# A change to a kernel

A Trainium2 kernel in raw Bass for eight cores. Each change is traced through the code before it is run; then its result is given, and at the end why.

## The inputs

The reference program's inputs, by name, type and shape, before any split over the cores:

~~~text
x: float32 [16, 128, 1024]
ctx_4096: float32 [16, 128, 1024]
L0_xattn_Wq: float32 [1024, 1024]
L0_xattn_bq: float32 [1024]
L0_xattn_Wk: float32 [1024, 256]
L0_xattn_bk: float32 [256]
L0_xattn_Wv: float32 [1024, 256]
L0_xattn_bv: float32 [256]
L0_xattn_Wo: float32 [1024, 1024]
L0_xattn_bo: float32 [1024]
L0_ffn_kernel: bool [1024, 1024]
L0_ffn_scale: float32 []
~~~

## The kernel

This version passes the check below. Parts that the changes do not touch are left out, as marked.

~~~python
import concourse.bass as bass
from concourse import mybir
F32 = mybir.dt.float32
F32R = mybir.dt.float32r
F16 = mybir.dt.float16
ALU = mybir.AluOpType
ACT = mybir.ActivationFunctionType
AX = mybir.AxisListType.X
N_CORES = 8
N_BATCH = 16
NB = N_BATCH // N_CORES
P = 128
D = 1024
KC = D // P
TOK = NB * P
HD = 32
NKV = 8
G = 4
U4 = P // HD
J = NKV // U4
KV = NKV * HD
HI, LO = 0, 1
TERMS = ((HI, HI), (HI, LO), (LO, HI))
EPS = 1e-5
SOFTMAX_SCALE = float(HD) ** -0.5
P_EXC = 0.8
N_EXC = round(D * P_EXC)
INHIBIT = -4.0
FFN_UP = 256.0
HALF = D // 2
KVX = TOK + 2 * KV
AHEAD = 3
RAW = 6
PR = 4
N_COLS = J * G + J + KV + 1
KB = 1024
WQ_PAIRS = KC // 2
KVX_CUT = TOK + KV
C_BK, C_BV, C_SCALE = J * G, J * G + J, J * G + J + KV
WQ0_AFTER = (6, 7, 7, 7)
def raw_order():
    order = []
    for k in range(KC):
        order += [("kvx", k, 0, KVX_CUT), ("kvx", k, KVX_CUT, KVX)] if k == 0 else [("kvx", k, 0, KVX)]
        order += [("wq", 0, pair) for pair in range(WQ_PAIRS) if WQ0_AFTER[pair] == k]
    order += [("wq", 1, pair) for pair in range(WQ_PAIRS)] + [("wo", k) for k in range(KC)]
    return order
RAW_CHUNKS = raw_order()
C_WQ1 = RAW_CHUNKS.index(("wq", 1, 0))
C_WO = RAW_CHUNKS.index(("wo", 0))
GROUPS = tuple((b, j) for j in range(J) for b in range(NB))
UNITS = tuple((b, j, g) for b, j in GROUPS for g in range(G))
N_UNIT = len(UNITS)
FFN_COLS = (((0, HALF), (HALF, D)), ((0, HALF), (HALF, D - P), (D - P, D)))
FFN_FIRST = (0, len(FFN_COLS[0]))
N_WARM = 24
SP_STEPS = (
    ("load_x", 0), ("load_raw", 0), ("load_raw", 1), ("load_raw", 2), ("load_raw", 3), ("load_raw", 4),
    ("load_raw", 5), ("load_x", 1), ("load_raw", 6), ("load_raw", 7), ("load_raw", 9), ("load_cols",),
    ("load_raw", 8), ("load_raw", 10), ("load_raw", 11), ("load_raw", 12), ("load_raw", 13), ("load_raw", 14),
    ("load_raw", 15), ("load_raw", 16), ("load_raw", 17), ("load_raw", 18), ("load_bo",), ("load_raw", 19),
    ("load_raw", 20), ("load_raw", 21), ("load_raw", 22), ("load_raw", 23), ("load_raw", 24), ("load_x2", 0),
    ("load_x2", 1), ("store", 0, 0), ("store", 0, 1), ("store", 1, 0), ("store", 1, 1), ("store", 1, 2),)
POOL_STEPS = (
    ("inv_std", 0), ("split_lo", 4, 0, 1), ("split_lo", 5, 0, 1), ("inv_std", 1), ("split_lo", 9, 0, 1),
    ("split_lo", 8, 0, 2), ("scale_consts",), ("split_lo", 12, 1, 2), ("split_lo", 13, 0, 2),
    ("split_lo", 14, 0, 1), ("split_lo", 15, 1, 2), ("split_lo", 16, 0, 1), ("normalise", 0),
    ("split_lo", 18, 0, 2), ("normalise", 1), ("split_lo", 18, 1, 2), ("normalise", 2), ("normalise", 3),
    ("normalise", 4), ("normalise", 5), ("split_lo", 17, 1, 2), ("normalise", 6), ("split_lo", 19, 1, 2),
    ("load_ffn",), ("normalise", 7), ("normalise", 8), ("split_lo", 20, 0, 2), ("normalise", 9),
    ("normalise", 10), ("split_lo", 20, 1, 2), ("split_lo", 21, 0, 2), ("normalise", 11), ("normalise", 12),
    ("normalise", 13), ("split_lo", 23, 1, 2), ("normalise", 14), ("normalise", 15), ("split_lo", 24, 0, 2),
    ("add_bo", 0), ("split_lo", 24, 1, 2), ("add_bo", 1), ("inv_std", 2), ("inv_std", 3),)
ACT_STEPS = (
    ("split_hi", 0), ("split_hi", 1), ("split_hi", 2), ("split_hi", 3), ("split_hi", 4), ("split_hi", 5),
    ("split_hi", 6), ("split_hi", 7), ("xt_out", 0), ("split_hi", 9), ("split_hi", 8), ("xt_out", 1),
    ("split_hi", 10), ("k_out", 0), ("split_hi", 12), ("split_hi", 11), ("k_out", 1), ("split_hi", 13),
    ("split_hi", 14), ("split_hi", 15), ("q_out", 0, 0), ("q_out", 0, 1), ("split_hi", 16), ("q_out", 0, 2),
    ("split_hi", 17), ("q_out", 0, 3), ("split_hi", 18), ("exps", 0), ("exps", 1), ("q_out", 1, 0), ("exps", 2),
    ("q_out", 1, 1), ("split_hi", 20), ("exps", 3), ("exps", 4), ("exps", 5), ("exps", 6), ("split_hi", 19),
    ("q_out", 1, 2), ("exps", 7), ("y_out", 0), ("exps", 8), ("q_out", 1, 3), ("split_hi", 21), ("pt_out", 5),
    ("exps", 9), ("exps", 10), ("exps", 11), ("exps", 12), ("y_out", 1), ("split_hi", 24), ("exps", 13),
    ("exps", 14), ("split_hi", 22), ("split_hi", 23), ("y_out", 2), ("exps", 15), ("pt_out", 14),
    ("pt_out", 15), ("y_out", 3), ("x2t_out", 0), ("x2t_out", 1),)
DVE_STEPS = (
    ("x_stats", 0), ("split_lo", 0, 0, 1), ("split_lo", 1, 0, 1), ("split_lo", 2, 0, 1), ("x_norm", 0),
    ("split_lo", 3, 0, 1), ("x_stats", 1), ("split_lo", 6, 0, 1), ("split_lo", 7, 0, 1), ("x_norm", 1),
    ("xt_out", 0), ("xt_out", 1), ("split_lo", 8, 1, 2), ("split_lo", 10, 1, 2), ("split_lo", 10, 0, 2),
    ("k_copy", 0), ("split_lo", 11, 0, 2), ("split_lo", 12, 0, 2), ("split_lo", 11, 1, 2),
    ("split_lo", 13, 1, 2), ("k_out", 0), ("q_out", 0, 0), ("k_out", 1), ("q_out", 0, 1),
    ("split_lo", 15, 0, 2), ("v_out", 0), ("q_out", 0, 2), ("row_max", 0), ("v_out", 1), ("q_out", 0, 3),
    ("row_max", 1), ("row_max", 2), ("recip", 0), ("q_out", 1, 0), ("k_copy", 1), ("recip", 1), ("row_max", 3),
    ("q_out", 1, 1), ("pt_out", 0), ("recip", 2), ("row_max", 4), ("row_max", 5), ("recip", 3), ("row_max", 6),
    ("pt_out", 1), ("recip", 4), ("pt_out", 2), ("recip", 5), ("split_lo", 17, 0, 2), ("pt_out", 3),
    ("recip", 6), ("row_max", 7), ("pt_out", 4), ("row_max", 8), ("recip", 7), ("q_out", 1, 2), ("y_out", 0),
    ("split_lo", 19, 0, 2), ("q_out", 1, 3), ("recip", 8), ("row_max", 9), ("row_max", 10), ("pt_out", 6),
    ("row_max", 11), ("recip", 9), ("pt_out", 7), ("recip", 10), ("row_max", 12), ("row_max", 13),
    ("recip", 11), ("pt_out", 8), ("recip", 12), ("row_max", 14), ("pt_out", 9), ("y_out", 1), ("pt_out", 10),
    ("recip", 13), ("split_lo", 21, 1, 2), ("pt_out", 11), ("row_max", 15), ("recip", 14),
    ("split_lo", 22, 1, 2), ("split_lo", 22, 0, 2), ("pt_out", 12), ("y_out", 2), ("recip", 15),
    ("split_lo", 23, 0, 2), ("pt_out", 13), ("x2_out", 0, 0), ("y_out", 3), ("x2_out", 0, 1), ("x2_stats", 0),
    ("x2_norm", 0), ("x2t_out", 0), ("x2_out", 1, 0), ("x2_out", 1, 1), ("x2_stats", 1), ("ffn_out", 0, 0),
    ("x2_norm", 1), ("x2t_out", 1), ("ffn_out", 0, 1), ("ffn_out", 1, 0), ("ffn_out", 1, 1), ("ffn_out", 1, 2),)
PE_STEPS = (
    ("kv_chunk", 0), ("kv_chunk", 1), ("transpose_x", 0), ("kv_chunk", 2), ("kv_chunk", 3), ("kv_chunk", 4),
    ("kv_chunk", 5), ("kv_chunk", 6), ("transpose_x", 1), ("kv_chunk", 7), ("q_steps", 0, 0, 0, 1),
    ("q_steps", 0, 2, 0, 1), ("q_steps", 0, 1, 0, 1), ("q_steps", 0, 0, 1, 2), ("q_steps", 0, 2, 1, 2),
    ("q_steps", 0, 3, 0, 1), ("q_steps", 0, 2, 2, 3), ("q_steps", 0, 0, 2, 3), ("q_steps", 0, 3, 1, 2),
    ("q_steps", 0, 2, 3, 4), ("q_steps", 0, 1, 1, 2), ("q_steps", 0, 3, 2, 3), ("q_steps", 0, 1, 2, 3),
# ... lines 110 to 132 left out
def nth(table, *step):
    at = table.index(step)
    return sum(other[0] == step[0] for other in table[:at + 1])
PT_BY_ACT = tuple(step[1] for step in ACT_STEPS if step[0] == "pt_out")
def wait(engine, semaphore, count):
    if count > 0:
        engine.wait_ge(semaphore, count)
def attention_ffn(nc, kvx, x, wq, cols, wo, bo, ffn_w, out):
    base = (nc.sbuf_base + 31) // 32 * 32
    R_KVX = base
    R_WQ0 = R_KVX + KC * 2 * KVX * 4
    R_WQ1 = R_WQ0 + 32 * KB
    R_XT = R_WQ1 + 32 * KB
    R_QY = R_XT + 16 * KB
    R_KPK = R_QY + 16 * KB
    R_X = R_KPK + 16 * KB
    R_PT = R_X + 8 * KB
    R_RAW = R_PT + 8 * KB
    R_END = R_RAW + RAW * 4 * KB
    def at(name, shape, dtype, offset):
        return nc.alloc_sbuf_tensor_at(name, shape, dtype, offset=offset)
    cursor = [R_END]
    def const(name, shape, dtype):
        size = 4
        for s in shape[1:]:
            size *= s
        t = at(name, shape, dtype, cursor[0])
        cursor[0] += (size + 31) // 32 * 32
        return t
# ... lines 162 to 164 left out
    qy = at("qy", [P, J, G, 2, TOK], F32R, R_QY)
    kpk = [at(f"kpk{j}", [P, NB, 2, 2, 2, P], F32R, R_KPK + j * 8 * KB) for j in range(J)]
# ... lines 167 to 171 left out
    WO_A = 5
# ... lines 173 to 180 left out
    ident = const("ident", [P, P], F32)
    cols_s = const("cols_s", [P, N_COLS], F32)
# ... lines 183 to 187 left out
    ve = const("ve", [P, 1], F32)
    rstd = [const(f"rstd{i}", [P, 1], F32) for i in range(2)]
    bq_d = const("bq_d", [P, J * G], F32)
    rstd_q = [const(f"rstd_q{i}", [P, 1], F32) for i in range(2)]
    rstd_inh = [const(f"rstd_inh{i}", [P, 1], F32) for i in range(2)]
    nb = [const(f"nb{i}", [P, U4], F32) for i in range(AHEAD)]
    sums = [const(f"sums{i}", [P, U4], F32) for i in range(2)]
    rsum = [const(f"rsum{i}", [P, U4], F32) for i in range(2)]
    assert cursor[0] <= nc.sbuf_usable_end, (cursor[0], nc.sbuf_usable_end)
    bank = [nc.alloc_psum_tensor(f"bank{i}", [P, HALF], F32) for i in range(8)]
    k_bank, v_bank, x_t = bank[0:2], bank[2:4], bank[6:8]
    q_bank = [bank[4:8], [bank[4], bank[5], bank[4], bank[5]]]
    score, prob_t, y_bank = bank[0:3], [bank[3], bank[6]], bank[7]
# ... lines 201 to 203 left out
    def sem(name):
        return nc.alloc_semaphore(name)
    kvx_loaded = [sem(f"kvx_loaded{i}") for i in range(KC + 1)]
    raw_loaded = [sem(f"raw_loaded{i}") for i in range(RAW)]
    x_loaded = [sem(f"x_loaded{b}") for b in range(NB)]
    x2_loaded = [sem(f"x2_loaded{b}") for b in range(NB)]
    out_stored = [sem(f"out_stored{b}") for b in range(NB)]
    const_loaded, bo_loaded, ffn_loaded = sem("const_loaded"), sem("bo_loaded"), sem("ffn_loaded")
    const_made, k_zeroed = sem("const_made"), sem("k_zeroed")
    raw_hi, raw_lo_dve, raw_lo_pool = sem("raw_hi"), sem("raw_lo_dve"), sem("raw_lo_pool")
    kv_done, k_hi, k_ready, v_ready = sem("kv_done"), sem("k_hi"), sem("k_ready"), sem("v_ready")
    k_low = sem("k_low")
    ln_stat, ln_var, ln_ve, ln_rstd, ln_scale = (
        sem("ln_stat"), sem("ln_var"), sem("ln_ve"), sem("ln_rstd"), sem("ln_scale"))
    xn_ready, xt_done, xt_hi, xt_ready = sem("xn_ready"), sem("xt_done"), sem("xt_hi"), sem("xt_ready")
    q_done, q_hi, q_ready = sem("q_done"), sem("q_hi"), sem("q_ready")
    qk_done, neg_max_ready = sem("qk_done"), sem("neg_max_ready")
    exp_done, rsum_ready, prob_ready = sem("exp_done"), sem("rsum_ready"), sem("prob_ready")
    tp_done, pv_done = sem("tp_done"), sem("pv_done")
    pt_ready_dve, pt_ready_act = sem("pt_ready_dve"), sem("pt_ready_act")
    y_hi, y_ready = sem("y_hi"), sem("y_ready")
    xbo_ready, o_done, x2_ready = sem("xbo_ready"), sem("o_done"), sem("x2_ready")
    xn2_ready, x2t_done, x2t_hi, x2t_ready = (
        sem("xn2_ready"), sem("x2t_done"), sem("x2t_hi"), sem("x2t_ready"))
    ffn_done, out_ready = sem("ffn_done"), sem("out_ready")
    N_CONST_MADE = 6
    def raw_part(i, part):
        chunk = RAW_CHUNKS[i]
        if chunk[0] == "kvx":
            _, k, c0, c1 = chunk
            return kvx_s[:, k, part, c0:c1], kvx_raw[k][:, c0:c1]
        slot = raw[slot_use(i) % RAW]
        if chunk[0] == "wq":
            _, j, pair = chunk
            return wq_s[j][:, pair, part, :, :].rearrange("p k c -> p (k c)"), slot[:, :]
        return wo_part(chunk[1], part), slot[:, :]
    def slot_use(i):
        return sum(c[0] != "kvx" for c in RAW_CHUNKS[:i])
    def kvx_count(i):
        return sum(c[0] == "kvx" for c in RAW_CHUNKS[:i])
    def slot_chunk(u):
        return [i for i, c in enumerate(RAW_CHUNKS) if c[0] != "kvx"][u]
    def wo_part(k, part):
        return wo_a[:, k, part, :] if k < WO_A else wo_b[:, k - WO_A, part, :]
    def lo_count(table, i, part):
        pieces = [step for step in table if step[0] == "split_lo"]
        return max((n + 1 for n, (_, chunk, h, halves) in enumerate(pieces)
                    if chunk == i and (part is None or halves == 1 or h == part)), default=0)
    def wait_split(engine, *chunks, part=None):
        wait(engine, raw_lo_pool, max(lo_count(POOL_STEPS, i, part) for i in chunks))
        wait(engine, raw_lo_dve, max(lo_count(DVE_STEPS, i, part) for i in chunks))
    def wait_pt(engine, units):
        by_act = sum(n < units for n in PT_BY_ACT)
        wait(engine, pt_ready_dve, units - by_act)
        wait(engine, pt_ready_act, by_act)
    def half(tile):
        return slice(tile * 2 * HD, (tile + 1) * 2 * HD), slice((1 - tile) * 2 * HD, (2 - tile) * 2 * HD)
    def k_block(u, j, part):
        return kpk[j][u * HD:(u + 1) * HD, :, u // 2, part, u % 2, :]
    def q_count(j, g):
        return j * G + g + 1
    block = nc.Block()
    with block:
        @block.sync
        def _(sp):
            def load_x(b):
                sp.dma_start(x_raw[b][:, :], x[b * P:(b + 1) * P, :]).then_inc(x_loaded[b], 16)
            def load_cols():
                sp.dma_start(cols_s[:, :], cols).then_inc(const_loaded, 16)
            def load_raw(i):
                if RAW_CHUNKS[i][0] == "kvx":
                    _, k, c0, c1 = RAW_CHUNKS[i]
                    sp.dma_start(kvx_raw[k][:, c0:c1], kvx[k, :, c0:c1]).then_inc(kvx_loaded[kvx_count(i)], 16)
                else:
                    u = slot_use(i)
                    if u >= RAW:
                        wait_split(sp, slot_chunk(u - RAW))
                    src = wq[RAW_CHUNKS[i][1], RAW_CHUNKS[i][2]] if i < C_WO else wo[RAW_CHUNKS[i][1]]
                    sp.dma_start(raw[u % RAW][:, :], src).then_inc(raw_loaded[u % RAW], 16)
            def load_bo():
                sp.wait_ge(q_done, G)
                sp.dma_start(bo_s[:, :], bo.partition_broadcast(P)).then_inc(bo_loaded, 16)
            def load_x2(b):
                sp.wait_ge(q_done, J * G)
                sp.dma_start(x2[b][:, :], x[b * P:(b + 1) * P, :]).then_inc(x2_loaded[b], 16)
            def store(b, i):
                c0, c1 = FFN_COLS[b][i]
                sp.wait_ge(out_ready, FFN_FIRST[b] + i + 1)
                sp.dma_start(out[b * P:(b + 1) * P, c0:c1], x2[b][:, c0:c1]).then_inc(out_stored[b], 16)
            for step, *i in SP_STEPS:
                if step == "load_x":
                    load_x(*i)
                elif step == "load_cols":
                    load_cols()
                elif step == "load_raw":
                    load_raw(*i)
                elif step == "load_bo":
                    load_bo()
                elif step == "load_x2":
                    load_x2(*i)
                elif step == "store":
                    store(*i)
            for b in range(NB):
                sp.wait_ge(out_stored[b], len(FFN_COLS[b]) * 16)
        @block.gpsimd
        def _(pool):
            pool.memset(ident[:, :], 0.0).then_inc(const_made, 1)
            pool.memset(minus_half[:, :], -0.5).then_inc(const_made, 1)
            pool.memset(eps_s[:, :], EPS).then_inc(const_made, 1)
            pool.wait_ge(const_made, 3)
            pool.affine_select(out=ident[:, :], in_=ident[:, :], compare_op=ALU.not_equal, fill=1.0,
                               base=0, pattern=[[-1, P]], channel_multiplier=1).then_inc(const_made, 1)
            for j in range(J):
                pool.memset(kpk[j][:, :, :, :, :, :].rearrange("p b t h s k -> p (b t h s k)").bitcast(F32),
                            0.0).then_inc(k_zeroed, 1)
            def inv_std(i):
                b = i % NB
                pool.wait_ge(ln_var, i + 1)
                pool.tensor_tensor(ve[:, :], mv[b][:, 1:2], eps_s[:, :], ALU.add).then_inc(ln_ve, 1)
                pool.wait_ge(ln_ve, i + 1)
                pool.tensor_tensor(rstd[b][:, :], ve[:, :], minus_half[:, :], ALU.pow).then_inc(ln_rstd, 1)
                pool.wait_ge(ln_rstd, i + 1)
                pool.tensor_scalar((rstd_q if i < NB else rstd_inh)[b][:, :], rstd[b][:, :],
                                   SOFTMAX_SCALE if i < NB else INHIBIT, None, ALU.mult).then_inc(ln_scale, 1)
            def split_lo(i, h, halves):
                lo, whole = raw_part(i, LO)
                hi, _ = raw_part(i, HI)
                width = whole.shape[1] // halves
                cols = slice(h * width, (h + 1) * width)
                pool.wait_ge(raw_hi, nth(ACT_STEPS, "split_hi", i))
                pool.tensor_tensor(lo[:, cols], whole[:, cols], hi[:, cols].bitcast(F32),
                                   ALU.subtract).then_inc(raw_lo_pool, 1)
            def scale_consts():
                pool.wait_ge(const_loaded, 16)
                pool.tensor_scalar(scale_d[:, :], cols_s[:, C_SCALE:C_SCALE + 1], 1.0 / FFN_UP, None,
                                   ALU.mult).then_inc(const_made, 1)
                pool.tensor_scalar(bq_d[:, :], cols_s[:, 0:J * G], SOFTMAX_SCALE, None,
                                   ALU.mult).then_inc(const_made, 1)
            def normalise(n):
                pool.wait_ge(rsum_ready, n + 1)
                pool.tensor_tensor(pr[n % PR][:, :, :], pr[n % PR][:, :, :],
                                   rsum[n % 2][:, :].unsqueeze(2).broadcast_to([P, U4, P]),
                                   ALU.mult).then_inc(prob_ready, 1)
            def add_bo(b):
                pool.wait_ge(bo_loaded, 16)
                pool.wait_ge(x2_loaded[b], 16)
                pool.tensor_tensor(x2[b][:, :], x2[b][:, :], bo_s[:, :], ALU.add).then_inc(xbo_ready, 1)
            def load_ffn():
                pool.wait_ge(q_done, J * G)
                pool.dma_start(ffn_s[:, :, :], ffn_w.rearrange("(k p) n -> p k n", p=P)).then_inc(ffn_loaded, 16)
            for step, *i in POOL_STEPS:
                if step == "split_lo":
                    split_lo(*i)
                elif step == "inv_std":
                    inv_std(*i)
                elif step == "scale_consts":
                    scale_consts()
                elif step == "normalise":
                    normalise(*i)
                elif step == "load_ffn":
                    load_ffn()
                elif step == "add_bo":
                    add_bo(*i)
        @block.scalar
        def _(act):
            def split_hi(i):
                if RAW_CHUNKS[i][0] == "kvx":
                    act.wait_ge(kvx_loaded[kvx_count(i)], 16)
                else:
                    u = slot_use(i)
                    act.wait_ge(raw_loaded[u % RAW], 16 * (u // RAW + 1))
                if i == C_WQ1:
                    wait_split(act, *[c for c in range(C_WQ1) if RAW_CHUNKS[c][0] == "kvx"])
                if i == C_WO:
                    act.wait_ge(kv_done, J + NB)
                if i == C_WO + WO_A:
                    act.wait_ge(q_done, G)
                hi, whole = raw_part(i, HI)
                act.activation(hi, whole, ACT.Copy).then_inc(raw_hi, 1)
            def xt_out(b):
                for r in range(2):
                    act.wait_ge(xt_done, 2 * b + r + 1)
                    act.activation(xt[:, 4 * r:4 * r + 4, HI, b * P:(b + 1) * P],
                                   x_t[r][:, :].rearrange("p (k t) -> p k t", k=4), ACT.Copy).then_inc(xt_hi, 1)
            def k_out(j):
                act.wait_ge(kv_done, j + 1)
                act.wait_ge(k_zeroed, j + 1)
                act.wait_ge(const_loaded, 16)
                for u in range(U4):
                    rows = slice(u * HD, (u + 1) * HD)
                    act.activation(k_block(u, j, HI), k_bank[j][rows, 0:TOK].rearrange("p (b k) -> p b k", b=NB),
                                   ACT.Identity, bias=cols_s[rows, C_BK + j:C_BK + j + 1]).then_inc(k_hi, 1)
            def q_out(j, g):
                act.wait_ge(q_done, q_count(j, g))
                act.wait_ge(const_made, N_CONST_MADE)
                m = j * G + g
                act.activation(qy[:, j, g, :, :], q_bank[j][g][:, 0:TOK].unsqueeze(1).broadcast_to([P, 2, TOK]),
                               ACT.Identity, bias=bq_d[:, m:m + 1]).then_inc(q_hi, 1)
            def exps(n):
                act.wait_ge(neg_max_ready, n + 1)
                wait(act, tp_done, n - PR + 1)
                wait(act, rsum_ready, n - 1)
                for u in range(U4):
                    last = act.activation(pr[n % PR][:, u, :], score[n % AHEAD][:, u * P:(u + 1) * P], ACT.Exp,
                                          bias=nb[n % AHEAD][:, u:u + 1],
                                          accum_out=sums[n % 2][:, u:u + 1])
                last.then_inc(exp_done, 1)
            def y_out(grp):
                b, j = GROUPS[grp]
                act.wait_ge(pv_done, grp + 1)
                act.activation(qy[:, j, :, HI, b * P:(b + 1) * P],
                               y_bank[:, :].rearrange("p (g q) -> p g q", g=G), ACT.Copy).then_inc(y_hi, 1)
            def pt_out(n):
                act.wait_ge(tp_done, n + 1)
                wait(act, pv_done, n // G - 1)
                act.activation(pt[n // G % 2][:, :, n % G, :], prob_t[n % 2][:, :].rearrange("p (u q) -> p u q", u=U4),
                               ACT.Copy).then_inc(pt_ready_act, 1)
            def x2t_out(b):
                for r in range(2):
                    act.wait_ge(x2t_done, 2 * b + r + 1)
                    act.activation(xnt[b][:, HI, 4 * r:4 * r + 4, :],
                                   x2t_bank[b][r][:, :].rearrange("p (k t) -> p k t", k=4), ACT.Copy,
                                   scale=FFN_UP).then_inc(x2t_hi, 1)
# ... lines 427 to 444 left out
        def _(dve):
            def split_lo(i, h, halves):
                lo, whole = raw_part(i, LO)
                hi, _ = raw_part(i, HI)
                width = whole.shape[1] // halves
                cols = slice(h * width, (h + 1) * width)
                dve.wait_ge(raw_hi, nth(ACT_STEPS, "split_hi", i))
                dve.tensor_tensor(lo[:, cols], whole[:, cols], hi[:, cols].bitcast(F32),
                                  ALU.subtract).then_inc(raw_lo_dve, 1)
            def ln_stats(i, src, h):
                if h == 0:
                    wait(dve, ln_var, i)
                dve.bn_stats(st[:, h, :], src[:, h * HALF:(h + 1) * HALF]).then_inc(ln_stat, 1)
            def ln_aggregate(i):
                dve.wait_ge(ln_stat, 2 * i + 2)
                dve.bn_aggr(mv[i % NB][:, :], st[:, :, :].rearrange("p a b -> p (a b)")).then_inc(ln_var, 1)
            def x_stats(b):
                dve.wait_ge(x_loaded[b], 16)
                for h in range(2):
                    ln_stats(b, x_raw[b], h)
                ln_aggregate(b)
            def x_norm(b):
                dve.wait_ge(ln_scale, b + 1)
                dve.tensor_scalar(x_raw[b][:, :], x_raw[b][:, :], mv[b][:, 0:1], rstd_q[b][:, 0:1],
                                  ALU.subtract, ALU.mult).then_inc(xn_ready, 1)
            def xt_out(b):
                for r in range(2):
                    dve.wait_ge(xt_hi, 2 * b + r + 1)
                    dst = xt[:, 4 * r:4 * r + 4, :, b * P:(b + 1) * P]
                    dve.tensor_tensor(dst[:, :, LO, :], x_t[r][:, :].rearrange("p (k t) -> p k t", k=4),
                                      dst[:, :, HI, :].bitcast(F32), ALU.subtract).then_inc(xt_ready, 1)
            def k_out(j):
                dve.wait_ge(const_loaded, 16)
                for u in range(U4):
                    rows = slice(u * HD, (u + 1) * HD)
                    dve.wait_ge(k_hi, U4 * j + u + 1)
                    dve.scalar_tensor_tensor(
                        out=k_block(u, j, LO), in0=k_bank[j][rows, 0:TOK].rearrange("p (b k) -> p b k", b=NB),
                        scalar=cols_s[rows, C_BK + j:C_BK + j + 1], in1=k_block(u, j, HI).bitcast(F32),
                        op0=ALU.add, op1=ALU.subtract).then_inc(k_low, 1)
            def k_copy(j):
                dve.wait_ge(k_hi, U4 * (j + 1))
                for tile in range(2):
                    own, other = half(tile)
                    last = dve.tensor_copy(
                        kpk[j][other, :, tile, HI, :, :].rearrange("p b s k -> p b (s k)"),
                        kpk[j][own, :, tile, HI, :, :].rearrange("p b s k -> p b (s k)"))
                last.then_inc(k_ready, 1)
            def v_out(b):
                dve.wait_ge(const_loaded, 16)
                dve.wait_ge(kv_done, J + b + 1)
                dve.tensor_tensor(v_s[:, b, :], v_bank[b][:, 0:KV], cols_s[:, C_BV:C_BV + KV],
                                  ALU.add).then_inc(v_ready, 1)
            def q_out(j, g):
                dve.wait_ge(q_hi, q_count(j, g))
                m = j * G + g
                for tile in range(2):
                    own, other = half(tile)
                    last = dve.scalar_tensor_tensor(
                        out=qy[other, j, g, tile, :], in0=q_bank[j][g][own, 0:TOK], scalar=bq_d[own, m:m + 1],
                        in1=qy[own, j, g, tile, :].bitcast(F32), op0=ALU.add, op1=ALU.subtract)
                last.then_inc(q_ready, 1)
            def row_max(n):
                dve.wait_ge(qk_done, n + 1)
                dve.tensor_reduce(nb[n % AHEAD][:, :], score[n % AHEAD][:, :].rearrange("p (u k) -> p u k", u=U4),
                                  AX, ALU.max, negate=True).then_inc(neg_max_ready, 1)
            def recip(n):
                dve.wait_ge(exp_done, n + 1)
                wait(dve, prob_ready, n - 1)
                dve.reciprocal(rsum[n % 2][:, :], sums[n % 2][:, :]).then_inc(rsum_ready, 1)
            def pt_out(n):
                dve.wait_ge(tp_done, n + 1)
                wait(dve, pv_done, n // G - 1)
                dve.tensor_copy(pt[n // G % 2][:, :, n % G, :],
                                prob_t[n % 2][:, :].rearrange("p (u q) -> p u q", u=U4)).then_inc(pt_ready_dve, 1)
            def y_out(grp):
                b, j = GROUPS[grp]
                dve.wait_ge(y_hi, grp + 1)
                dst = qy[:, j, :, :, b * P:(b + 1) * P]
                dve.tensor_tensor(dst[:, :, LO, :], y_bank[:, :].rearrange("p (g q) -> p g q", g=G),
                                  dst[:, :, HI, :].bitcast(F32), ALU.subtract).then_inc(y_ready, 1)
            def x2_out(b, h):
                dve.wait_ge(o_done, 2 * b + h + 1)
                dve.wait_ge(xbo_ready, b + 1)
                cols = slice(h * HALF, (h + 1) * HALF)
                dve.tensor_tensor(x2[b][:, cols], o_bank[b][h][:, :], x2[b][:, cols],
                                  ALU.add).then_inc(x2_ready, 1)
                dve.wait_ge(x2_ready, 2 * b + h + 1)
                ln_stats(NB + b, x2[b], h)
            def x2_stats(b):
                ln_aggregate(NB + b)
            def x2_norm(b):
                dve.wait_ge(ln_scale, NB + b + 1)
                dve.tensor_scalar(xn2[b][:, 0:N_EXC], x2[b][:, 0:N_EXC], mv[b][:, 0:1], rstd[b][:, 0:1],
                                  ALU.subtract, ALU.mult)
                dve.tensor_scalar(xn2[b][:, N_EXC:D], x2[b][:, N_EXC:D], mv[b][:, 0:1], rstd_inh[b][:, 0:1],
                                  ALU.subtract, ALU.mult).then_inc(xn2_ready, 1)
            def x2t_out(b):
                for r in range(2):
                    dve.wait_ge(x2t_hi, 2 * b + r + 1)
                    dve.scalar_tensor_tensor(
                        out=xnt[b][:, LO, 4 * r:4 * r + 4, :],
                        in0=x2t_bank[b][r][:, :].rearrange("p (k t) -> p k t", k=4), scalar=FFN_UP,
                        in1=xnt[b][:, HI, 4 * r:4 * r + 4, :],
                        op0=ALU.mult, op1=ALU.subtract).then_inc(x2t_ready, 1)
            def ffn_out(b, i):
                dve.wait_ge(ffn_done, FFN_FIRST[b] + i + 1)
                c0, c1 = FFN_COLS[b][i]
                cols = slice(c0, c1)
                dve.scalar_tensor_tensor(out=x2[b][:, cols], in0=ffn_bank[b][i][:, 0:c1 - c0], scalar=scale_d[:, 0:1],
                                         in1=x2[b][:, cols], op0=ALU.mult, op1=ALU.add).then_inc(out_ready, 1)
            for step, *i in DVE_STEPS:
                if step == "split_lo":
# ... lines 558 to 564 left out
                elif step == "k_out":
                    k_out(*i)
                elif step == "v_out":
                    v_out(*i)
                elif step == "q_out":
                    q_out(*i)
                elif step == "k_copy":
                    k_copy(*i)
                elif step == "row_max":
                    row_max(*i)
                elif step == "recip":
                    recip(*i)
                elif step == "pt_out":
                    pt_out(*i)
# ... lines 579 to 586 left out
                elif step == "x2t_out":
                    x2t_out(*i)
                elif step == "ffn_out":
                    ffn_out(*i)
        @block.tensor
        def _(pe):
            def kv_chunk(k):
                wait_split(pe, RAW_CHUNKS.index(("kvx", k, 0, KVX if k else KVX_CUT)))
                for j in range(J):
                    for w_part, c_part in TERMS:
                        last = pe.matmul(k_bank[j][:, 0:TOK],
                                         kvx_s[:, k, w_part, TOK + j * P:TOK + (j + 1) * P],
                                         kvx_s[:, k, c_part, 0:TOK],
                                         start=k == 0 and (w_part, c_part) == TERMS[0],
                                         stop=k == KC - 1 and (w_part, c_part) == TERMS[-1])
                    if k == KC - 1:
                        last.then_inc(kv_done, 1)
                if k == 0:
                    wait_split(pe, RAW_CHUNKS.index(("kvx", k, KVX_CUT, KVX)))
                for b in range(NB):
                    for c_part, w_part in TERMS:
                        last = pe.matmul(v_bank[b][:, 0:KV], kvx_s[:, k, c_part, b * P:(b + 1) * P],
                                         kvx_s[:, k, w_part, TOK + KV:TOK + 2 * KV],
                                         start=k == 0 and (c_part, w_part) == TERMS[0],
                                         stop=k == KC - 1 and (c_part, w_part) == TERMS[-1])
                    if k == KC - 1:
                        last.then_inc(kv_done, 1)
            def transpose_x(b):
                pe.wait_ge(xn_ready, b + 1)
                for r in range(2):
                    wait(pe, xt_ready, 2 * (b - 1) + r + 1)
                    for k in range(4):
                        c = 4 * r + k
                        last = pe.transpose(x_t[r][:, k * P:(k + 1) * P], x_raw[b][:, c * P:(c + 1) * P],
                                            ident[:, :])
                    last.then_inc(xt_done, 1)
            def q_steps(j, g, k0, k1):
                for k in range(k0, k1):
                    if k == 0 and j == 0:
                        pe.wait_ge(xt_ready, 2 * NB)
                    if k == 0 and j == 1:
                        pe.wait_ge(q_ready, q_count(0, g) if g < 2 else q_count(1, g - 2))
                    wait_split(pe, RAW_CHUNKS.index(("wq", j, k // 2)), part=k % 2)
                    for w_part, x_part in TERMS:
                        last = pe.matmul(q_bank[j][g][:, 0:TOK],
                                         wq_s[j][:, k // 2, w_part, k % 2, g * P:(g + 1) * P], xt[:, k, x_part, :],
                                         start=k == 0 and (w_part, x_part) == TERMS[0],
                                         stop=k == KC - 1 and (w_part, x_part) == TERMS[-1])
                    if k == KC - 1:
                        last.then_inc(q_done, 1)
            def scores(n):
                b, j, g = UNITS[n]
                pe.wait_ge(q_ready, q_count(j, g))
                if (b, g) == (0, 0):
                    pe.wait_ge(k_low, U4 * (j + 1))
                    pe.wait_ge(k_ready, j + 1)
                if n == 1:
                    pe.wait_ge(k_low, U4 * J)
                if n == 2:
                    pe.wait_ge(v_ready, 1)
                wait(pe, exp_done, n - AHEAD + 1)
                for tile in range(2):
                    for k_p in (HI, LO):
                        last = pe.matmul(score[n % AHEAD][:, tile * 2 * P:(tile + 1) * 2 * P],
                                         qy[:, j, g, tile, b * P:(b + 1) * P],
                                         kpk[j][:, b, tile, k_p, :, :].rearrange("p s k -> p (s k)"),
                                         start=k_p == HI, stop=k_p == LO)
                last.then_inc(qk_done, 1)
            def transpose_p(n):
                pe.wait_ge(prob_ready, n + 1)
                if n == 0:
                    pe.wait_ge(v_ready, NB)
                if n == 1:
                    pe.wait_ge(q_ready, q_count(0, 2))
                wait_pt(pe, n - 1)
                for u in range(U4):
                    last = pe.transpose(prob_t[n % 2][:, u * P:(u + 1) * P], pr[n % PR][:, u, :], ident[:, :])
                last.then_inc(tp_done, 1)
            def attend(grp):
                b, j = GROUPS[grp]
                wait_pt(pe, G * (grp + 1))
                if grp == 0:
                    pe.wait_ge(q_ready, q_count(0, 3))
                wait(pe, y_ready, grp)
                for u in range(U4):
                    head = j * U4 + u
                    last = pe.matmul(y_bank[u * HD:(u + 1) * HD, :], v_s[:, b, head * HD:(head + 1) * HD],
                                     pt[grp % 2][:, u, :, :].rearrange("p g q -> p (g q)"), start=True, stop=True)
                last.then_inc(pv_done, 1)
# ... lines 676 to 693 left out
            def transpose_x2(b):
                pe.wait_ge(xn2_ready, b + 1)
                if b == 0:
                    wait_pt(pe, N_UNIT)
                    pe.wait_ge(exp_done, N_UNIT)
                for r in range(2):
                    for k in range(4):
                        c = 4 * r + k
                        last = pe.transpose(x2t_bank[b][r][:, k * P:(k + 1) * P],
                                            xn2[b][:, c * P:(c + 1) * P], ident[:, :])
                    last.then_inc(x2t_done, 1)
            def ffn(b, s0, s1):
                for s in range(s0, s1):
# ... lines 707 to 716 left out
                    for part in (HI, LO):
                        last = pe.matmul(ffn_bank[b][i][:, 0:c1 - c0], xnt[b][:, part, k, :], ffn_s[:, k, c0:c1],
                                         start=k == 0 and part == HI, stop=k == KC - 1 and part == LO)
                    if k == KC - 1:
                        last.then_inc(ffn_done, 1)
            pe.wait_ge(const_made, 4)
            for _ in range(N_WARM):
                pe.transpose(x_t[1][:, 0:P], ident[:, :], ident[:, :])
            for step, *i in PE_STEPS:
                if step == "kv_chunk":
                    kv_chunk(*i)
                elif step == "transpose_x":
                    transpose_x(*i)
                elif step == "q_steps":
# ... lines 731 to 743 left out
def kernel(x, ctx_4096, L0_xattn_Wq, L0_xattn_bq, L0_xattn_Wk, L0_xattn_bk, L0_xattn_Wv, L0_xattn_bv,
# ... lines 745 to 771 left out
    args = [nc.dram_tensor(n, a.shape, mybir.dt.from_np(a.dtype), kind="ExternalInput").ap()
            for n, a in in_maps[0].items()]
    out = nc.dram_tensor("out", (TOK, D), F32, kind="ExternalOutput").ap()
# ... lines 775 to 778 left out
~~~

## The check

Each version is built for the chip and then run in the instruction-level simulator with its race detector on. The run must end, and the outputs must be finite and agree with the reference within bounds. A version can fail by a data race, a semaphore race, a deadlock, NaN or inf, wrong values, a read of memory that it has not written, or a refusal by the build. The simulator fills memory that was never written with NaN and refuses most reads of bytes that still belong to an earlier tile.

## Change 1, to the kernel above

~~~diff
--- before.py
+++ after.py
@@ -53,13 +53,15 @@
 N_UNIT = len(UNITS)
 FFN_COLS = (((0, HALF), (HALF, D)), ((0, HALF), (HALF, D - P), (D - P, D)))
 FFN_FIRST = (0, len(FFN_COLS[0]))
-N_WARM = 24
+N_WARM = 16
+N_FILL = 28
 SP_STEPS = (
-    ("load_x", 0), ("load_raw", 0), ("load_raw", 1), ("load_raw", 2), ("load_raw", 3), ("load_raw", 4),
-    ("load_raw", 5), ("load_x", 1), ("load_raw", 6), ("load_raw", 7), ("load_raw", 9), ("load_cols",),
+    ("load_raw", 0), ("load_raw", 1), ("load_raw", 2), ("load_x", 0), ("load_raw", 3), ("load_raw", 4),
+    ("load_x", 1), ("load_raw", 5), ("load_raw", 6), ("load_raw", 7), ("load_raw", 9), ("load_cols",),
     ("load_raw", 8), ("load_raw", 10), ("load_raw", 11), ("load_raw", 12), ("load_raw", 13), ("load_raw", 14),
-    ("load_raw", 15), ("load_raw", 16), ("load_raw", 17), ("load_raw", 18), ("load_bo",), ("load_raw", 19),
-    ("load_raw", 20), ("load_raw", 21), ("load_raw", 22), ("load_raw", 23), ("load_raw", 24), ("load_x2", 0),
+    ("spread_k", 0), ("spread_k", 1), ("load_raw", 15), ("load_raw", 16), ("load_raw", 17), ("load_raw", 18),
+    ("load_bo",), ("load_raw", 19), ("load_raw", 20), ("load_raw", 21), ("load_raw", 22), ("load_raw", 23),
+    ("load_raw", 24), ("move_q", 0), ("move_q", 1), ("move_q", 2), ("move_q", 3), ("load_x2", 0),
     ("load_x2", 1), ("store", 0, 0), ("store", 0, 1), ("store", 1, 0), ("store", 1, 1), ("store", 1, 2),)
 POOL_STEPS = (
     ("inv_std", 0), ("split_lo", 4, 0, 1), ("split_lo", 5, 0, 1), ("inv_std", 1), ("split_lo", 9, 0, 1),
@@ -74,7 +76,7 @@
 ACT_STEPS = (
     ("split_hi", 0), ("split_hi", 1), ("split_hi", 2), ("split_hi", 3), ("split_hi", 4), ("split_hi", 5),
     ("split_hi", 6), ("split_hi", 7), ("xt_out", 0), ("split_hi", 9), ("split_hi", 8), ("xt_out", 1),
-    ("split_hi", 10), ("k_out", 0), ("split_hi", 12), ("split_hi", 11), ("k_out", 1), ("split_hi", 13),
+    ("k_out", 0), ("k_out", 1), ("split_hi", 10), ("split_hi", 12), ("split_hi", 11), ("split_hi", 13),
     ("split_hi", 14), ("split_hi", 15), ("q_out", 0, 0), ("q_out", 0, 1), ("split_hi", 16), ("q_out", 0, 2),
     ("split_hi", 17), ("q_out", 0, 3), ("split_hi", 18), ("exps", 0), ("exps", 1), ("q_out", 1, 0), ("exps", 2),
     ("q_out", 1, 1), ("split_hi", 20), ("exps", 3), ("exps", 4), ("exps", 5), ("exps", 6), ("split_hi", 19),
@@ -85,22 +87,22 @@
 DVE_STEPS = (
     ("x_stats", 0), ("split_lo", 0, 0, 1), ("split_lo", 1, 0, 1), ("split_lo", 2, 0, 1), ("x_norm", 0),
     ("split_lo", 3, 0, 1), ("x_stats", 1), ("split_lo", 6, 0, 1), ("split_lo", 7, 0, 1), ("x_norm", 1),
-    ("xt_out", 0), ("xt_out", 1), ("split_lo", 8, 1, 2), ("split_lo", 10, 1, 2), ("split_lo", 10, 0, 2),
-    ("k_copy", 0), ("split_lo", 11, 0, 2), ("split_lo", 12, 0, 2), ("split_lo", 11, 1, 2),
-    ("split_lo", 13, 1, 2), ("k_out", 0), ("q_out", 0, 0), ("k_out", 1), ("q_out", 0, 1),
-    ("split_lo", 15, 0, 2), ("v_out", 0), ("q_out", 0, 2), ("row_max", 0), ("v_out", 1), ("q_out", 0, 3),
-    ("row_max", 1), ("row_max", 2), ("recip", 0), ("q_out", 1, 0), ("k_copy", 1), ("recip", 1), ("row_max", 3),
-    ("q_out", 1, 1), ("pt_out", 0), ("recip", 2), ("row_max", 4), ("row_max", 5), ("recip", 3), ("row_max", 6),
-    ("pt_out", 1), ("recip", 4), ("pt_out", 2), ("recip", 5), ("split_lo", 17, 0, 2), ("pt_out", 3),
-    ("recip", 6), ("row_max", 7), ("pt_out", 4), ("row_max", 8), ("recip", 7), ("q_out", 1, 2), ("y_out", 0),
-    ("split_lo", 19, 0, 2), ("q_out", 1, 3), ("recip", 8), ("row_max", 9), ("row_max", 10), ("pt_out", 6),
-    ("row_max", 11), ("recip", 9), ("pt_out", 7), ("recip", 10), ("row_max", 12), ("row_max", 13),
-    ("recip", 11), ("pt_out", 8), ("recip", 12), ("row_max", 14), ("pt_out", 9), ("y_out", 1), ("pt_out", 10),
-    ("recip", 13), ("split_lo", 21, 1, 2), ("pt_out", 11), ("row_max", 15), ("recip", 14),
-    ("split_lo", 22, 1, 2), ("split_lo", 22, 0, 2), ("pt_out", 12), ("y_out", 2), ("recip", 15),
-    ("split_lo", 23, 0, 2), ("pt_out", 13), ("x2_out", 0, 0), ("y_out", 3), ("x2_out", 0, 1), ("x2_stats", 0),
-    ("x2_norm", 0), ("x2t_out", 0), ("x2_out", 1, 0), ("x2_out", 1, 1), ("x2_stats", 1), ("ffn_out", 0, 0),
-    ("x2_norm", 1), ("x2t_out", 1), ("ffn_out", 0, 1), ("ffn_out", 1, 0), ("ffn_out", 1, 1), ("ffn_out", 1, 2),)
+    ("xt_out", 0), ("xt_out", 1), ("k_out", 0), ("k_out", 1), ("split_lo", 8, 1, 2), ("split_lo", 10, 1, 2),
+    ("split_lo", 10, 0, 2), ("split_lo", 11, 0, 2), ("split_lo", 12, 0, 2), ("split_lo", 11, 1, 2),
+    ("split_lo", 13, 1, 2), ("q_out", 0, 0), ("q_out", 0, 1), ("split_lo", 15, 0, 2), ("v_out", 0),
+    ("q_out", 0, 2), ("row_max", 0), ("v_out", 1), ("q_out", 0, 3), ("row_max", 1), ("row_max", 2),
+    ("recip", 0), ("q_out", 1, 0), ("recip", 1), ("row_max", 3), ("q_out", 1, 1), ("pt_out", 0), ("recip", 2),
+    ("row_max", 4), ("row_max", 5), ("recip", 3), ("row_max", 6), ("pt_out", 1), ("recip", 4), ("pt_out", 2),
+    ("recip", 5), ("split_lo", 17, 0, 2), ("pt_out", 3), ("recip", 6), ("row_max", 7), ("pt_out", 4),
+    ("row_max", 8), ("recip", 7), ("q_out", 1, 2), ("y_out", 0), ("split_lo", 19, 0, 2), ("q_out", 1, 3),
+    ("recip", 8), ("row_max", 9), ("row_max", 10), ("pt_out", 6), ("row_max", 11), ("recip", 9), ("pt_out", 7),
+    ("recip", 10), ("row_max", 12), ("row_max", 13), ("recip", 11), ("pt_out", 8), ("recip", 12),
+    ("row_max", 14), ("pt_out", 9), ("y_out", 1), ("pt_out", 10), ("recip", 13), ("split_lo", 21, 1, 2),
+    ("pt_out", 11), ("row_max", 15), ("recip", 14), ("split_lo", 22, 1, 2), ("split_lo", 22, 0, 2),
+    ("pt_out", 12), ("y_out", 2), ("recip", 15), ("split_lo", 23, 0, 2), ("pt_out", 13), ("x2_out", 0, 0),
+    ("y_out", 3), ("x2_out", 0, 1), ("x2_stats", 0), ("x2_norm", 0), ("x2t_out", 0), ("x2_out", 1, 0),
+    ("x2_out", 1, 1), ("x2_stats", 1), ("ffn_out", 0, 0), ("x2_norm", 1), ("x2t_out", 1), ("ffn_out", 0, 1),
+    ("ffn_out", 1, 0), ("ffn_out", 1, 1), ("ffn_out", 1, 2),)
 PE_STEPS = (
     ("kv_chunk", 0), ("kv_chunk", 1), ("transpose_x", 0), ("kv_chunk", 2), ("kv_chunk", 3), ("kv_chunk", 4),
     ("kv_chunk", 5), ("kv_chunk", 6), ("transpose_x", 1), ("kv_chunk", 7), ("q_steps", 0, 0, 0, 1),
@@ -191,6 +193,8 @@
     rstd_q = [const(f"rstd_q{i}", [P, 1], F32) for i in range(2)]
     rstd_inh = [const(f"rstd_inh{i}", [P, 1], F32) for i in range(2)]
     nb = [const(f"nb{i}", [P, U4], F32) for i in range(AHEAD)]
+    q_low = [const(f"q_low{i}", [P, TOK], F32R) for i in range(2)]
+    k_split = [at(f"k_split{j}", [P, 2, TOK], F32R, r) for j, r in enumerate((R_PT, cursor[0] - 2 * KB))]
     sums = [const(f"sums{i}", [P, U4], F32) for i in range(2)]
     rsum = [const(f"rsum{i}", [P, U4], F32) for i in range(2)]
     assert cursor[0] <= nc.sbuf_usable_end, (cursor[0], nc.sbuf_usable_end)
@@ -211,8 +215,10 @@
     const_loaded, bo_loaded, ffn_loaded = sem("const_loaded"), sem("bo_loaded"), sem("ffn_loaded")
     const_made, k_zeroed = sem("const_made"), sem("k_zeroed")
     raw_hi, raw_lo_dve, raw_lo_pool = sem("raw_hi"), sem("raw_lo_dve"), sem("raw_lo_pool")
-    kv_done, k_hi, k_ready, v_ready = sem("kv_done"), sem("k_hi"), sem("k_ready"), sem("v_ready")
+    kv_done, k_hi, v_ready = sem("kv_done"), sem("k_hi"), sem("v_ready")
     k_low = sem("k_low")
+    k_spread = [sem(f"k_spread{j}") for j in range(J)]
+    q_moved = [sem(f"q_moved{g}") for g in range(G)]
     ln_stat, ln_var, ln_ve, ln_rstd, ln_scale = (
         sem("ln_stat"), sem("ln_var"), sem("ln_ve"), sem("ln_rstd"), sem("ln_scale"))
     xn_ready, xt_done, xt_hi, xt_ready = sem("xn_ready"), sem("xt_done"), sem("xt_hi"), sem("xt_ready")
@@ -227,6 +233,7 @@
         sem("xn2_ready"), sem("x2t_done"), sem("x2t_hi"), sem("x2t_ready"))
     ffn_done, out_ready = sem("ffn_done"), sem("out_ready")
     N_CONST_MADE = 6
+    N_SPREAD = 3 * U4
     def raw_part(i, part):
         chunk = RAW_CHUNKS[i]
         if chunk[0] == "kvx":
@@ -258,8 +265,6 @@
         wait(engine, pt_ready_act, by_act)
     def half(tile):
         return slice(tile * 2 * HD, (tile + 1) * 2 * HD), slice((1 - tile) * 2 * HD, (2 - tile) * 2 * HD)
-    def k_block(u, j, part):
-        return kpk[j][u * HD:(u + 1) * HD, :, u // 2, part, u % 2, :]
     def q_count(j, g):
         return j * G + g + 1
     block = nc.Block()
@@ -280,6 +285,23 @@
                         wait_split(sp, slot_chunk(u - RAW))
                     src = wq[RAW_CHUNKS[i][1], RAW_CHUNKS[i][2]] if i < C_WO else wo[RAW_CHUNKS[i][1]]
                     sp.dma_start(raw[u % RAW][:, :], src).then_inc(raw_loaded[u % RAW], 16)
+            def spread_k(j):
+                sp.wait_ge(k_zeroed, j + 1)
+                sp.wait_ge(k_hi, j + 1)
+                sp.wait_ge(k_low, j + 1)
+                for u in range(U4):
+                    own = slice(u * HD, (u + 1) * HD)
+                    low = slice((u + 2) % U4 * HD, ((u + 2) % U4 + 1) * HD)
+                    for rows, part in ((own, HI), (low, HI), (own, LO)):
+                        sp.dma_start(kpk[j][rows, :, u // 2, part, u % 2, :].bitcast(F32),
+                                     k_split[j][own, part, :].rearrange("p (b k) -> p b k", b=NB).bitcast(F32)
+                                     ).then_inc(k_spread[j], 16)
+            def move_q(g):
+                sp.wait_ge(q_ready, q_count(1, g))
+                for tile in range(2):
+                    own, other = half(tile)
+                    sp.dma_start(qy[other, 1, g, tile, :].bitcast(F32),
+                                 q_low[g % 2][own, :].bitcast(F32)).then_inc(q_moved[g], 16)
             def load_bo():
                 sp.wait_ge(q_done, G)
                 sp.dma_start(bo_s[:, :], bo.partition_broadcast(P)).then_inc(bo_loaded, 16)
@@ -297,6 +319,10 @@
                     load_cols()
                 elif step == "load_raw":
                     load_raw(*i)
+                elif step == "spread_k":
+                    spread_k(*i)
+                elif step == "move_q":
+                    move_q(*i)
                 elif step == "load_bo":
                     load_bo()
                 elif step == "load_x2":
@@ -387,12 +413,9 @@
                                    x_t[r][:, :].rearrange("p (k t) -> p k t", k=4), ACT.Copy).then_inc(xt_hi, 1)
             def k_out(j):
                 act.wait_ge(kv_done, j + 1)
-                act.wait_ge(k_zeroed, j + 1)
                 act.wait_ge(const_loaded, 16)
-                for u in range(U4):
-                    rows = slice(u * HD, (u + 1) * HD)
-                    act.activation(k_block(u, j, HI), k_bank[j][rows, 0:TOK].rearrange("p (b k) -> p b k", b=NB),
-                                   ACT.Identity, bias=cols_s[rows, C_BK + j:C_BK + j + 1]).then_inc(k_hi, 1)
+                act.activation(k_split[j][:, HI, :], k_bank[j][:, 0:TOK], ACT.Identity,
+                               bias=cols_s[:, C_BK + j:C_BK + j + 1]).then_inc(k_hi, 1)
             def q_out(j, g):
                 act.wait_ge(q_done, q_count(j, g))
                 act.wait_ge(const_made, N_CONST_MADE)
@@ -475,21 +498,10 @@
                                       dst[:, :, HI, :].bitcast(F32), ALU.subtract).then_inc(xt_ready, 1)
             def k_out(j):
                 dve.wait_ge(const_loaded, 16)
-                for u in range(U4):
-                    rows = slice(u * HD, (u + 1) * HD)
-                    dve.wait_ge(k_hi, U4 * j + u + 1)
-                    dve.scalar_tensor_tensor(
-                        out=k_block(u, j, LO), in0=k_bank[j][rows, 0:TOK].rearrange("p (b k) -> p b k", b=NB),
-                        scalar=cols_s[rows, C_BK + j:C_BK + j + 1], in1=k_block(u, j, HI).bitcast(F32),
-                        op0=ALU.add, op1=ALU.subtract).then_inc(k_low, 1)
-            def k_copy(j):
-                dve.wait_ge(k_hi, U4 * (j + 1))
-                for tile in range(2):
-                    own, other = half(tile)
-                    last = dve.tensor_copy(
-                        kpk[j][other, :, tile, HI, :, :].rearrange("p b s k -> p b (s k)"),
-                        kpk[j][own, :, tile, HI, :, :].rearrange("p b s k -> p b (s k)"))
-                last.then_inc(k_ready, 1)
+                dve.wait_ge(k_hi, j + 1)
+                dve.scalar_tensor_tensor(
+                    out=k_split[j][:, LO, :], in0=k_bank[j][:, 0:TOK], scalar=cols_s[:, C_BK + j:C_BK + j + 1],
+                    in1=k_split[j][:, HI, :].bitcast(F32), op0=ALU.add, op1=ALU.subtract).then_inc(k_low, 1)
             def v_out(b):
                 dve.wait_ge(const_loaded, 16)
                 dve.wait_ge(kv_done, J + b + 1)
@@ -498,6 +510,15 @@
             def q_out(j, g):
                 dve.wait_ge(q_hi, q_count(j, g))
                 m = j * G + g
+                if j == 1:
+                    if g < 2:
+                        dve.wait_ge(k_spread[1], 16 * N_SPREAD)
+                    else:
+                        dve.wait_ge(q_moved[g - 2], 2 * 16)
+                    dve.scalar_tensor_tensor(
+                        out=q_low[g % 2][:, :], in0=q_bank[j][g][:, 0:TOK], scalar=bq_d[:, m:m + 1],
+                        in1=qy[:, j, g, 0, :].bitcast(F32), op0=ALU.add, op1=ALU.subtract).then_inc(q_ready, 1)
+                    return
                 for tile in range(2):
                     own, other = half(tile)
                     last = dve.scalar_tensor_tensor(
@@ -568,8 +589,6 @@
                     v_out(*i)
                 elif step == "q_out":
                     q_out(*i)
-                elif step == "k_copy":
-                    k_copy(*i)
                 elif step == "row_max":
                     row_max(*i)
                 elif step == "recip":
@@ -590,6 +609,9 @@
                     ffn_out(*i)
         @block.tensor
         def _(pe):
+            def warm(n):
+                for _ in range(n):
+                    pe.transpose(x_t[1][:, 0:P], ident[:, :], ident[:, :])
             def kv_chunk(k):
                 wait_split(pe, RAW_CHUNKS.index(("kvx", k, 0, KVX if k else KVX_CUT)))
                 for j in range(J):
@@ -611,6 +633,8 @@
                                          stop=k == KC - 1 and (c_part, w_part) == TERMS[-1])
                     if k == KC - 1:
                         last.then_inc(kv_done, 1)
+                if k == 0:
+                    warm(N_FILL)
             def transpose_x(b):
                 pe.wait_ge(xn_ready, b + 1)
                 for r in range(2):
@@ -636,12 +660,14 @@
                         last.then_inc(q_done, 1)
             def scores(n):
                 b, j, g = UNITS[n]
-                pe.wait_ge(q_ready, q_count(j, g))
+                if j == 0:
+                    pe.wait_ge(q_ready, q_count(j, g))
+                elif b == 0:
+                    pe.wait_ge(q_moved[g], 2 * 16)
                 if (b, g) == (0, 0):
-                    pe.wait_ge(k_low, U4 * (j + 1))
-                    pe.wait_ge(k_ready, j + 1)
+                    pe.wait_ge(k_spread[j], 16 * N_SPREAD)
                 if n == 1:
-                    pe.wait_ge(k_low, U4 * J)
+                    pe.wait_ge(k_low, J)
                 if n == 2:
                     pe.wait_ge(v_ready, 1)
                 wait(pe, exp_done, n - AHEAD + 1)
@@ -720,8 +746,7 @@
                     if k == KC - 1:
                         last.then_inc(ffn_done, 1)
             pe.wait_ge(const_made, 4)
-            for _ in range(N_WARM):
-                pe.transpose(x_t[1][:, 0:P], ident[:, :], ident[:, :])
+            warm(N_WARM)
             for step, *i in PE_STEPS:
                 if step == "kv_chunk":
                     kv_chunk(*i)
~~~

### Trace

1. Hunks in order.
 - N_WARM goes from 24 to 16 and N_FILL = 28 is new (bank 7).
 - SP_STEPS: x loads move; spread_k and move_q are added.
 - ACT_STEPS and DVE_STEPS: k_out moves up; k_copy goes.
 - `q_low` (two tiles of 1 KB) and `k_split` (two tiles of 2 KB, at R_PT and at `cursor[0] - 2 * KB`).
 - Semaphores: k_ready goes; k_spread[2] and q_moved[4] come; N_SPREAD = 12. k_block goes.
 - SP bodies of spread_k and move_q, with dispatch.
 - ACT k_out and DVE k_out: one instruction per j into k_split. DVE q_out: new path for j == 1.
 - PE: warm(), a fill after kv_chunk(0), new waits in scores.

2. Space. TOK = 256, so q_low is 256*4 = 1024 B per tile. The regions sum to 48+32+32+16+16+16+8+8+24 = 200 KB = 204800 B. Printed constants: ident 512, cols_s 267*4 = 1068, padded to 1088, and ve, rstd, bq_d, rstd_q, rstd_inh, nb, sums, rsum 32+64+32+64+64+96+64+64 = 480. With q_low 2048 this gives 208928 B. The Trainium skill's SBUF page puts usable space near 208 KiB = 212992 B, which leaves about 4 KB. Lines 183 to 187 and sbuf_base are not shown. The small names used elsewhere (st, mv, eps_s, minus_half, scale_d) need a few hundred bytes, so the sum probably fits, though an unseen larger constant cannot be excluded.

3. Aliasing of k_split[1]. `cursor[0] - 2 * KB` is read just after both q_low tiles, so HI lies on q_low[0] and LO on q_low[1]. Can q_low be written while spread_k(1) still reads? For g = 0 and 1 the code has `dve.wait_ge(k_spread[1], 16 * N_SPREAD)` = 192. spread_k issues 4*3 = 12 DMAs of 16, total 192, so only full completion of all twelve satisfies it. That holds despite the DMA page's warning on sharing one semaphore, because no intermediate value is waited for.

4. Reuse of q_low. q_out(1,2) overwrites q_low[0] after `q_moved[g - 2], 2 * 16`: q_moved[0] = 32, the sum of both tiles' DMAs. q_out(1,3) uses q_moved[1] = 32. Each g has its own semaphore.

5. Aliasing of k_split[0] with R_PT. The declarations of pt and other overlays (lines 167 to 180) are left out. If pt lies there, its first writer is pt_out(0), after tp_done 1. PE reaches transpose_p(0) only after prob_ready 1, which descends from scores(0), which waited `k_spread[0]` for 192. The reads are therefore finished. Any early occupant of R_PT cannot be judged from the printed lines; kvx_raw is apparently in WQ1, since `if i == C_WQ1` waits for the kvx splits.

6. Values of spread_k. Old layout: block u at rows u*32, tile u//2, slot u%2, for HI and LO; k_copy put HI also on rows 64 away. New for u = 0: own rows 0–31, low rows 64–95; u = 2: own 64–95, low 0–31; u = 3: own 96–127, low 32–63. HI goes to own and low, LO to own. The old copy also carried the neighbour slot's zeros; those come from the memset, and `sp.wait_ge(k_zeroed, j + 1)` orders it. Shapes are [32, 2, 128] on both sides. Both sides are bitcast to F32, so there is no cast, which the DMA page would allow only from GpSimd.

7. k_split is written first by ACT HI (k_hi j+1), then DVE LO (k_low j+1), and SP waits for both. DVE reads HI after k_hi. In DVE k_out, in0 is PSUM, and scalar (cols_s) and in1 (k_split) are in SBUF, so only one tensor comes from PSUM; scalar and in1 start at partition 0.

8. PSUM banks 0 and 1. scores(0) overwrites bank 0: k_spread[0] implies SP saw k_low ≥ 1, so ACT and DVE have read it. scores(1) overwrites bank 1: `pe.wait_ge(k_low, J)` = 2, matching one increment per j. scores(2) keeps v_ready. ACT k_out(1) on bank 1 may overlap DVE k_out(0) on bank 0; those banks differ.

9. move_q values. in1 is `qy[:, j, g, 0, :]`, filled with HI on all 128 partitions by ACT before q_hi. The move overwrites tile 0 rows 64–127 and tile 1 rows 0–63 only after q_ready 5+g, which follows that read. Sources are own rows 0–63 and 64–127, as in the old instruction. Does q_ready still free the bank for q_steps(1,2)? q_out(1,0) reads bank 4 and then increments, and PE waits for 5. Yes.

10. scores for j = 1. Units 8–11 have b = 0 and wait q_moved[0..3] = 32 each. Units 12–15 have b = 1 and need no wait if scores are issued in n order, which the counting of qk_done demands. Unit 8 also waits k_spread[1]. y_out for j = 1 writes qy after pv_done, later than those scores.

11. Deadlock, first part: spread_k(0) stands before load_raw(15). It needs k_out on ACT and DVE, which need kv_done 1 and 2 and const_loaded. load_cols precedes it on SP; kv_chunk(7) needs chunk 9, loaded and split before. ACT k_out precedes split_hi(10), and no chunk at or above 15 is needed. No cycle.

12. Deadlock, second part: move_q(0) follows load_raw(23) and load_raw(24). Chunk 23 is slot use 14, so it waits for use 8 = chunk 17, split by Pool after normalise(5) and by DVE after recip(5); chunk 24 waits for chunk 18. PE must not stop at scores(8) before those. They need scores up to 6 (row_max(6) precedes) and tp_done 3 (pt_out(2) precedes recip(5)). scores(8) already needs exp_done 6, and exps(5) needs tp_done 2. Whether transpose_p(2) precedes scores(8) lies in the omitted PE_STEPS; an order with scores(8) ahead of it would be strange for a three-deep score ring, but this remains unseen.

13. After that, DVE row_max(8) precedes q_out(1,2). It needs scores(8), hence q_moved[0], hence q_out(1,0), which is earlier on DVE. move_q(2) waits q_ready 7 from q_out(1,2), which waits q_moved[0], earlier on SP. move_q(3) needs q_out(1,3), which waits q_moved[1]. load_x2 comes after; its consumers add_bo are at Pool's end. The chain advances.

14. Fill. warm(28) writes bank 7 after kv_chunk(0), before transpose_x(0); k_bank and v_bank are 0–3, and nobody reads bank 7 yet. ident was awaited through const_made 4. PE completes matmuls in program order.

15. Removed waits. ACT's k_zeroed wait is replaced on SP; k_ready's printed waits are all replaced. Raw split counts come from the tables, and no split step was lost.

16. Weighing. No fault follows from the printed lines. The riskiest access is q_low on top of k_split[1], closed by `dve.wait_ge(k_spread[1], 16 * N_SPREAD)`. Residual doubt is the unseen PE order, unseen overlays at R_PT and the space margin. The forecast is that this version passes.

Verdict before the run: it passes the check (chance of passing: 85 in 100).

### Result

The version passed the check.

## Why change 1 passed

A near version deadlocked:

~~~text
DeadlockException: Deadlock detected!
simulate(): machine quiescent with 20 timeline(s) still parked — deadlock:
  core 0 I-1132: parked on SemWait { wait: SyncWait { sync_type: semaphore, id: 150, ant_name: Some("q_ready"), wait_mode: sem_ge_imm, wait_value: Some(1), wait_reg: None }, receive_overhead_ns: 12 }
  core 0 I-155: parked on SemWait { wait: SyncWait { sync_type: semaphore, id: 132, ant_name: Some("k_low"), wait_mode: sem_ge_imm, wait_value: Some(2), wait_reg: None }, receive_overhead_ns: 0 }
[cut]
~~~

From that version to this one:

~~~diff
--- before.py
+++ after.py
@@ -77,5 +77,5 @@
     ("split_hi", 0), ("split_hi", 1), ("split_hi", 2), ("split_hi", 3), ("split_hi", 4), ("split_hi", 5),
     ("split_hi", 6), ("split_hi", 7), ("xt_out", 0), ("split_hi", 9), ("split_hi", 8), ("xt_out", 1),
-    ("split_hi", 10), ("k_out", 0), ("split_hi", 12), ("split_hi", 11), ("k_out", 1), ("split_hi", 13),
+    ("k_out", 0), ("k_out", 1), ("split_hi", 10), ("split_hi", 12), ("split_hi", 11), ("split_hi", 13),
     ("split_hi", 14), ("split_hi", 15), ("q_out", 0, 0), ("q_out", 0, 1), ("split_hi", 16), ("q_out", 0, 2),
     ("split_hi", 17), ("q_out", 0, 3), ("split_hi", 18), ("exps", 0), ("exps", 1), ("q_out", 1, 0), ("exps", 2),
@@ -88,7 +88,7 @@
     ("x_stats", 0), ("split_lo", 0, 0, 1), ("split_lo", 1, 0, 1), ("split_lo", 2, 0, 1), ("x_norm", 0),
     ("split_lo", 3, 0, 1), ("x_stats", 1), ("split_lo", 6, 0, 1), ("split_lo", 7, 0, 1), ("x_norm", 1),
-    ("xt_out", 0), ("xt_out", 1), ("split_lo", 8, 1, 2), ("split_lo", 10, 1, 2), ("split_lo", 10, 0, 2),
-    ("split_lo", 11, 0, 2), ("split_lo", 12, 0, 2), ("split_lo", 11, 1, 2), ("split_lo", 13, 1, 2),
-    ("k_out", 0), ("q_out", 0, 0), ("k_out", 1), ("q_out", 0, 1), ("split_lo", 15, 0, 2), ("v_out", 0),
+    ("xt_out", 0), ("xt_out", 1), ("k_out", 0), ("k_out", 1), ("split_lo", 8, 1, 2), ("split_lo", 10, 1, 2),
+    ("split_lo", 10, 0, 2), ("split_lo", 11, 0, 2), ("split_lo", 12, 0, 2), ("split_lo", 11, 1, 2),
+    ("split_lo", 13, 1, 2), ("q_out", 0, 0), ("q_out", 0, 1), ("split_lo", 15, 0, 2), ("v_out", 0),
     ("q_out", 0, 2), ("row_max", 0), ("v_out", 1), ("q_out", 0, 3), ("row_max", 1), ("row_max", 2),
     ("recip", 0), ("q_out", 1, 0), ("recip", 1), ("row_max", 3), ("q_out", 1, 1), ("pt_out", 0), ("recip", 2),
~~~

The easiest place to break was the in-order SP queue. `("spread_k", 0), ("spread_k", 1)` now stand before `("load_raw", 15)`, and spread_k(1) holds SP at `sp.wait_ge(k_low, j + 1)`, value 2. ACT runs `("split_hi", 15), ("q_out", 0, 0)` in that order, so q_hi cannot reach 1 until chunk 15 is loaded.

DVE_STEPS keeps this safe: `("xt_out", 1), ("k_out", 0), ("k_out", 1)` come before any `q_out`. Both k_low increments then need only k_hi and const_loaded, and nothing at or above chunk 15.

In the near version DVE had `("k_out", 0), ("q_out", 0, 0), ("k_out", 1)`. That closes a cycle. SP waits for k_low 2 from k_out(1), which is queued behind q_out(0, 0). That waits for q_hi from ACT, which is stopped at split_hi(15). split_hi(15) needs load_raw(15), behind SP's wait. The diff moves ACT's k_out as well, but in the near version both stood before split_hi(15) already, so the DVE order is what closed the cycle.

The message fits. In the printed code only PE waits for `q_ready` at 1, so I-1132 is PE's, starved by the same q_out(0, 0). `k_low` at 2 is waited for by SP in spread_k(1) and by PE in scores(1); PE is already held at `q_ready`, so I-155 is SP's. The message was cut, so the ACT and DVE waits are read from the code. The deciding rule comes from the code: each engine's steps are issued in table order, and a wait holds all that follow.

On a chip. No chip run of this version is shown, and a pass in the simulator leaves that open.

The trace in hindsight. The forecast was right. Step 11 decided it: spread_k stands before load_raw(15), and "no chunk at or above 15 is needed". It did not quote DVE's order of k_out against q_out(0, 0), the point on which the near version hung, and the closing step named the q_low overlay as riskiest instead. The recounted figures hold: 208928 bytes, 192 per spread, chunk 17 for use 8, and chunk 18 (use 9) as the one that chunk 24 (use 15) waits for. Step 5's "apparently in WQ1", step 12's place of scores(8) and step 2's unseen constants rested on left-out lines. The pass settles in the simulator that the build found space and that no deadlock or race was met there.

To carry over. When a change puts a waiting DMA step ahead of loads on one queue, follow each increment it waits for back through the producing engine's step table, and check that nothing queued before that producer depends on a load held behind the wait.
